# A change to a kernel

A Trainium2 kernel in raw Bass for eight cores. Each change is traced through the code before it is run; then its result is given, and at the end why.

## The inputs

From the reference program:

~~~python
kernel_name = 'mk_seq_preln_d1_jaxref_1024_0b9fb0'
def setup_inputs(seed: int = 0):
    np.random.seed(seed)
    _w = jnp.asarray
    def _L0_attn_setup():
        import jax, jax.numpy as jnp
        import numpy as np
        D_MODEL = 1024
        NUM_HEADS = 16
        HEAD_DIM = D_MODEL // NUM_HEADS
        BATCH = 4
        SEQ = 2048
        def circulant(x, c, b):
            d = c.shape[0]
            y = jnp.fft.irfft(jnp.fft.rfft(x, axis=-1) * jnp.fft.rfft(c), n=d, axis=-1)
            return y + b
        key = jax.random.key(seed)
        ks = jax.random.split(key, 9)
        scale = 1.0 / np.sqrt(D_MODEL)
        inp = {'x': jax.random.normal(ks[0], (BATCH, SEQ, D_MODEL), dtype=jnp.float32), 'wq_c': jax.random.normal(ks[1], (D_MODEL,), dtype=jnp.float32) * scale, 'wq_b': jnp.zeros((D_MODEL,), dtype=jnp.float32), 'wk_c': jax.random.normal(ks[2], (D_MODEL,), dtype=jnp.float32) * scale, 'wk_b': jnp.zeros((D_MODEL,), dtype=jnp.float32), 'wv_c': jax.random.normal(ks[3], (D_MODEL,), dtype=jnp.float32) * scale, 'wv_b': jnp.zeros((D_MODEL,), dtype=jnp.float32), 'wo_c': jax.random.normal(ks[4], (D_MODEL,), dtype=jnp.float32) * scale, 'wo_b': jnp.zeros((D_MODEL,), dtype=jnp.float32)}
        return inp
    _L0_attn_in = _L0_attn_setup()
    def _L0_ffn_setup():
        import jax, jax.numpy as jnp
        import numpy as np
        B, S, D = (1, 2048, 1024)
        E, K, F = (8, 2, 1408)
        NS = 2
        SCALE = 2.5
        def _swiglu_mlp(x, wg, wu, wd):
            return jax.nn.silu(x @ wg) * (x @ wu) @ wd
        key = jax.random.key(seed)
        ks = jax.random.split(key, 8)
        s = 0.02
        return {'hidden_states': jax.random.normal(ks[0], (B, S, D), jnp.float32), 'gate_w': jax.random.normal(ks[1], (E, D), jnp.float32) * s, 'w_gate': jax.random.normal(ks[2], (E, D, F), jnp.float32) * s, 'w_up': jax.random.normal(ks[3], (E, D, F), jnp.float32) * s, 'w_down': jax.random.normal(ks[4], (E, F, D), jnp.float32) * s, 'sw_gate': jax.random.normal(ks[5], (D, F * NS), jnp.float32) * s, 'sw_up': jax.random.normal(ks[6], (D, F * NS), jnp.float32) * s, 'sw_down': jax.random.normal(ks[7], (F * NS, D), jnp.float32) * s}
    _L0_ffn_in = _L0_ffn_setup()
    _d = {
        "L0_attn_x": _L0_attn_in["x"],
        "L0_attn_wq_c": _L0_attn_in["wq_c"],
        "L0_attn_wq_b": _L0_attn_in["wq_b"],
        "L0_attn_wk_c": _L0_attn_in["wk_c"],
        "L0_attn_wk_b": _L0_attn_in["wk_b"],
        "L0_attn_wv_c": _L0_attn_in["wv_c"],
        "L0_attn_wv_b": _L0_attn_in["wv_b"],
        "L0_attn_wo_c": _L0_attn_in["wo_c"],
        "L0_attn_wo_b": _L0_attn_in["wo_b"],
        "L0_ffn_gate_w": _L0_ffn_in["gate_w"],
        "L0_ffn_w_gate": _L0_ffn_in["w_gate"],
        "L0_ffn_w_up": _L0_ffn_in["w_up"],
        "L0_ffn_w_down": _L0_ffn_in["w_down"],
        "L0_ffn_sw_gate": _L0_ffn_in["sw_gate"],
        "L0_ffn_sw_up": _L0_ffn_in["sw_up"],
        "L0_ffn_sw_down": _L0_ffn_in["sw_down"],
    }
    _x0 = _d["L0_attn_x"]
    _d["L0_attn_x"] = jax.random.normal(jax.random.fold_in(jax.random.key(seed), 1), (4, 4096, 1024), dtype=_x0.dtype)
    del _x0
    return _d
~~~

## The kernel

This version passes the check below. Parts that the changes do not touch are left out, as marked.

~~~python
import numpy as np
import ml_dtypes
from contextlib import ExitStack
import concourse.bass as bass
import concourse.mybir as mybir
from concourse.bass_utils import run_bass_kernel_spmd
F32 = mybir.dt.float32
BF16 = mybir.dt.bfloat16
U32 = mybir.dt.uint32
I32 = mybir.dt.int32
AF = mybir.ActivationFunctionType
ALU = mybir.AluOpType
AX = mybir.AxisListType
SEQ, OWN, D = 4096, 2048, 1024
NDT = 8
NH, HD, NPAIR = 16, 64, 8
NTF, NTO = 32, 16
NCH = 4
E, F, FS = 8, 1408, 2816
NFT, NFS = 11, 22
EPS = 1e-5
PJOBS = 44
NG = 8
TS = 256
NSUB = TS // 128
NT = (2 * OWN + E * (TS - 1)) // TS
TPE = OWN // TS
TILE = [i // 2 + (i % 2) * ((NT + 1) // 2) for i in range(NT)]
GU_CUT = [(0, 4), (4, 4), (8, 3)]
DN_CUT = [(0, 6), (6, 5)]
NSTEP = NPAIR * NCH
NUNIT = 32 * NSTEP
NPJ = PJOBS * NPAIR
TURN_AT = 6
NXG = 8
DW = D + 32
NSWG = 5
def proj_order():
    for g in range(NG):
        if g < NCH:
            yield g
        yield 4 + g
        yield from range(12 + 4 * g, 16 + 4 * g)
PROJ = list(proj_order())
def fill_jobs():
    for tt in range(4):
        for half in range(2):
            yield "out", tt, half, 8, 4
    yield "stat", 0, 0, 30, 1
    yield "norm", 0, 0, 30, 1
    yield "rows", 0, 0, 60, 1
    for tt in range(4):
        yield "turn", tt, 0, 8, 1
# ... lines 54 to 67 left out
FILL = list(fill_jobs())
BANKED = ("out", "turn", "logit", "rank", "gate", "up", "down")
NFILL = sum(j[0] in BANKED for j in FILL)
FILL_NO = {j[:3]: sum(x[0] in BANKED for x in FILL[:i]) for i, j in enumerate(FILL)}
def fill_value(cc, kind, a=0, b=0):
    return NFILL * cc + FILL_NO[kind, a, b] + 1
def slot_value(cc, kind, a=0, b=0):
    return NPJ + fill_value(cc, kind, a, b)
def paced(costs, units, first, last):
    upto, m, spent, total = [], 0, 0, sum(costs)
    for u in range(units):
        while m < len(costs) and spent < total * (u + 1 - first) / (last - first):
            spent += costs[m]
            m += 1
        upto.append(m)
    return upto
PROJ_UPTO = paced([4 if j < 12 else 1 for j in PROJ for _ in range(8)], 32, 0, 32)
FILL_UPTO = paced([c for _, _, _, n, c in FILL for _ in range(n)], 256, TURN_AT + 2, 250)
assert PROJ_UPTO[-1] == 8 * PJOBS and FILL_UPTO[-1] == sum(j[3] for j in FILL)
def fill_at(u):
    lo, hi = FILL_UPTO[u - 1] if u else 0, FILL_UPTO[u]
    steps, ends, at = [], [], 0
    for i, (_, _, _, n, _) in enumerate(FILL):
        steps += [(i, k) for k in range(n) if lo <= at + k < hi]
        at += n
        if (n and lo < at <= hi) or (not n and lo < at <= hi):
            ends.append(i)
    return steps, ends
FILL_AT = [fill_at(u) for u in range(256)]
FILL_ENDS = [[FILL[i] for i in ends] for _, ends in FILL_AT]
def banks_begun(n, kt):
    c, p = n // NPAIR, n % NPAIR
    if c == 0:
        return min(NPJ, PJOBS * (p + 1) + -(-PROJ_UPTO[kt] // 8))
    at, begun = 0, 0
    for kind, _, _, k, _ in FILL:
        if kind in BANKED and at < FILL_UPTO[32 * p + kt]:
            begun += 1
        at += k
    return NPJ + NFILL * (c - 1) + begun
def build_program():
    nc = bass.Bass("TRN2", target_bir_lowering=False)
    xf = nc.dram_tensor("xf", [SEQ, D], F32, kind="ExternalInput").ap()
    cq = nc.dram_tensor("cq", [D, D], F32, kind="ExternalInput").ap()
    ck = nc.dram_tensor("ck", [D, D], F32, kind="ExternalInput").ap()
    cv = nc.dram_tensor("cv", [D, D], F32, kind="ExternalInput").ap()
    co = nc.dram_tensor("co", [D, D], F32, kind="ExternalInput").ap()
    bT = nc.dram_tensor("bT", [128, 4 * NDT], F32, kind="ExternalInput").ap()
    bo = nc.dram_tensor("bo", [128, D], F32, kind="ExternalInput").ap()
    gwT = nc.dram_tensor("gwT", [D, E], F32, kind="ExternalInput").ap()
    wgu = [nc.dram_tensor(f"wgu{k}", [E * 128, 2 * NDT * n * 128], F32, kind="ExternalInput").ap()
           for k, (f0, n) in enumerate(GU_CUT)]
    wdn = [nc.dram_tensor(f"wdn{k}", [E * 128, n * D], F32, kind="ExternalInput").ap()
           for k, (f0, n) in enumerate(DN_CUT)]
    swgu_f = nc.dram_tensor("swgu", [NFS, 128, 2 * NDT * 128], F32, kind="ExternalInput").ap()
    swdn_f = nc.dram_tensor("swdn", [4, 128, NFS * 256], F32, kind="ExternalInput").ap()
    swgu = nc.dram_tensor("swgub", [NFS, 128, 2 * NDT * 128], BF16, kind="Internal").ap()
    swdn = nc.dram_tensor("swdnb", [4, 128, NFS * 256], BF16, kind="Internal").ap()
    kd = nc.dram_tensor("kd", [NPAIR, 128, SEQ], BF16, kind="Internal").ap()
    vd = nc.dram_tensor("vd", [NPAIR, 128, 32 * 130], BF16, kind="Internal").ap()
    qd = nc.dram_tensor("qd", [NPAIR, 128, OWN], BF16, kind="Internal").ap()
    out = nc.dram_tensor("out", [OWN, D], F32, kind="ExternalOutput").ap()
    xs = nc.dram_tensor("xs", [E * OWN, DW], BF16, kind="Internal").ap()
    xr = xf.rearrange("(t p) d -> t p d", p=128)
    outr = out.rearrange("(t p) d -> t p d", p=128)
    with ExitStack() as ctx:
        En = ctx.enter_context
        def sem(name):
            return En(nc.semaphore(name))
        consts = En(nc.sbuf_tensor("consts", [128, 8], F32))
        C_EPS = consts[:, 0:1]
        C_NHALF = consts[:, 1:2]
        C_EIGHTH = consts[:, 3:4]
        C_M12 = consts[:, 4:5]
        identB = En(nc.sbuf_tensor("identB", [128, 128], BF16))
        before = En(nc.sbuf_tensor("before", [128, 128], BF16))
        onesB = En(nc.sbuf_tensor("onesB", [128, 128], BF16))
        biasT = En(nc.sbuf_tensor("biasT", [128, 4 * NDT], F32))
        gw_sb = En(nc.sbuf_tensor("gw_sb", [128, NDT, E], BF16))
        mv1 = En(nc.sbuf_tensor("mv1", [128, NTF, 2], F32))
        ln1 = En(nc.sbuf_tensor("ln1", [128, NTF], F32))
        rs1 = En(nc.sbuf_tensor("rs1", [128, NTF], F32))
        nm1 = En(nc.sbuf_tensor("nm1", [128, NTF], F32))
        rev8 = En(nc.sbuf_tensor("rev8", [128, E], F32))
        region = En(nc.sbuf_tensor("region", [128, E], F32))
        eidx = En(nc.sbuf_tensor("eidx", [128, E], F32))
        ones8 = En(nc.sbuf_tensor("ones8", [128, E], F32))
        tsk = En(nc.sbuf_tensor("tsk", [128, TPE], F32))
        tidx = En(nc.sbuf_tensor("tidx", [128, NT], F32))
        prow = En(nc.sbuf_tensor("prow", [128, NSUB], F32))
        pint = En(nc.sbuf_tensor("pint", [128, 1], I32))
        sel = [En(nc.sbuf_tensor(f"sel{k}", [128, NTO, E], F32)) for k in range(2)]
        posf = [En(nc.sbuf_tensor(f"posf{k}", [128, NTO], F32)) for k in range(2)]
        wtok = [En(nc.sbuf_tensor(f"wtok{k}", [128, NTO], F32)) for k in range(2)]
        pos_i = En(nc.sbuf_tensor("pos_i", [128, NTO, 2], U32))
        tokf = En(nc.sbuf_tensor("tokf", [128, NTO], F32))
        widx = En(nc.sbuf_tensor("widx", [128, NT], U32))
        xidx = En(nc.sbuf_tensor("xidx", [128, NT, NSUB], U32))
        lg = En(nc.sbuf_tensor("lg", [128, NTO, E], F32))
        rka = En(nc.sbuf_tensor("rka", [128, NTO, E], F32))
        rkb = En(nc.sbuf_tensor("rkb", [128, NTO, E], F32))
        rm = [En(nc.sbuf_tensor(f"rm{k}", [128, NTO], F32)) for k in range(4)]
        ez = lg
        mask = En(nc.sbuf_tensor("mask", [128, NTO, E], BF16))
        cum = En(nc.sbuf_tensor("cum", [128, NTO + 1, E], BF16))
        te = [En(nc.sbuf_tensor(f"te{k}", [128, E], F32)) for k in range(4)]
        tk = En(nc.sbuf_tensor("tk", [128, E, TPE], F32))
        again = En(nc.sbuf_tensor("again", [128, NT], F32))
        onehot = En(nc.sbuf_tensor("onehot", [128, NT, E], F32))
        padf = En(nc.sbuf_tensor("padf", [128, NT, NSUB], F32))
        wrow8 = En(nc.sbuf_tensor("wrow8", [128, 3 * E], F32))
        wrow = En(nc.sbuf_tensor("wrow", [128, 4], F32))
        oidx = En(nc.sbuf_tensor("oidx", [128, NXG], U32))
        ti = [En(nc.sbuf_tensor(f"ti{k}", [128, NT], F32)) for k in range(5)]
        st6 = En(nc.sbuf_tensor("st6", [128, 4, 12], F32))
        mv = En(nc.sbuf_tensor("mv", [128, NTO, 2], F32))
        lnv = En(nc.sbuf_tensor("lnv", [128, NTO], F32))
        rs2 = En(nc.sbuf_tensor("rs2", [128, NTO], F32))
        nm2 = En(nc.sbuf_tensor("nm2", [128, NTO], F32))
        spot = (nc.sbuf_base + 63) // 64 * 64
        def place(name, shape, dt):
            nonlocal spot
            t = nc.alloc_sbuf_tensor_at(name, shape, dt, offset=spot)
            size = 4 if dt == F32 else 2
            for n in shape[1:]:
                size *= n
            spot += size
            return t
        core_at = spot
        QTp = [place(f"QTp{i}", [128, OWN], BF16) for i in range(2)]
        KTp = [place(f"KTp{i}", [128, SEQ], BF16) for i in range(2)]
        Vp = [place(f"Vp{i}", [128, 32, 130], BF16) for i in range(2)]
        PT = place("PT", [128, 4, 1024], BF16)
        outT = [place(f"outT{i}", [128, NPAIR, 512], BF16) for i in range(2)]
        orow = place("orow", [128, 2, 4, 128], BF16)
        rinv = place("rinv", [128, 2, 2, 4], F32)
        core_end = spot
        xnT = place("xnT", [128, NDT, SEQ], BF16)
        cqp = [place(f"cqp{i}", [128, NDT, 128], BF16) for i in range(2)]
        ckp = [place(f"ckp{i}", [128, NDT, 128], BF16) for i in range(2)]
        cvp = [place(f"cvp{i}", [128, NDT, 128], BF16) for i in range(2)]
        xst_at = spot
        xst = place("xst", [128, 12, D], F32)
        xnst = place("xnst", [128, 4, D], BF16)
        assert spot <= 229344, spot
        spot = xst_at
        zero = place("zero", [128, 8 * DW], BF16)
        spot = core_end
        co_sb = place("co_sb", [128, NDT, D], BF16)
        bo_sb = place("bo_sb", [128, D], F32)
# ... lines 218 to 223 left out
        ghs = place("ghs", [128, 2, 512], BF16)
        sst_at = spot
        sst = [place(f"sst{i}", [128, 2, 256], F32) for i in range(4)]
        x1c_at = spot
        x1c = place("x1c", [128, 4, D], F32)
        shared_end = spot
        assert spot <= 229344, spot
        egu, edn = [[], []], [[], []]
        spot = core_at
        for k, (f0, n) in enumerate(GU_CUT):
            egu[0].append(place(f"egu0{k}", [128, 2, NDT, n * 128], BF16))
        for k, (f0, n) in enumerate(DN_CUT):
            edn[0].append(place(f"edn0{k}", [128, n, D], BF16))
        assert spot <= core_end
        spot = core_end
        for k, (f0, n) in enumerate(GU_CUT):
            egu[1].append(place(f"egu1{k}", [128, 2, NDT, n * 128], BF16))
        for k, (f0, n) in enumerate(DN_CUT):
            edn[1].append(place(f"edn1{k}", [128, n, D], BF16))
        xeT = [place(f"xeT{i}", [128, NDT, TS], BF16) for i in range(2)]
        eprod = [place(f"eprod{i}", [128, NFT, TS], BF16) for i in range(2)]
        egs = place("egs", [128, 2, TS], BF16)
        yst = [place(f"yst{i}", [128, D], F32) for i in range(4)]
        xg = [place(f"xg{s}", [128, DW], BF16) for s in range(NXG)]
        assert spot - (NXG - 4) * 2 * DW <= x1c_at and spot <= shared_end, (spot, x1c_at)
        psS = [En(nc.psum_tensor(f"psS{i}", [128, 1024], F32)) for i in range(2)]
        psO = En(nc.psum_tensor("psO", [128, 1024], F32))
        psP = [En(nc.psum_tensor(f"psP{i}", [128, 512], F32)) for i in range(2)]
        psPb = [psP[i][:].bitcast(BF16) for i in range(2)]
        psOv = psO[:].rearrange("p (h x) -> p h x", x=512)[:, :, 0:260].rearrange(
            "p h (q e) -> p h q e", e=65)
        psT = [psS[i // 2][:, 512 * (i % 2):512 * (i % 2) + 512].bitcast(BF16) for i in range(4)]
        psGU = [psS[i // 2][:, 512 * (i % 2):512 * (i % 2) + 512] for i in range(4)]
        psD = [psO[:, 512 * i:512 * i + 512] for i in range(2)]
        set_up = sem("set_up")
        bias_in, gw_in = sem("bias_in"), sem("gw_in")
        xa_in = [sem(f"xa_in{i}") for i in range(3)]
        var1, rs1_ok, nm1_ok, norm1, tr1 = sem("var1"), sem("rs1_ok"), sem("nm1_ok"), sem("norm1"), sem("tr1")
        xnt_v, xnt_s = sem("xnt_v"), sem("xnt_s")
        v_ones, zero_ok = sem("v_ones"), sem("zero_ok")
        wq_in = [sem(f"wq_in{i}") for i in range(2)]
        wk_in = [sem(f"wk_in{i}") for i in range(2)]
        wv_in = [sem(f"wv_in{i}") for i in range(2)]
        proj, fill, slot_ev = sem("proj"), sem("fill"), sem("slot_ev")
# ... lines 268 to 272 left out
        sh_cast = sem("sh_cast")
        co_in, bo_in, x_in, bo_add = sem("co_in"), sem("bo_in"), sem("x_in"), sem("bo_add")
        vstep = sem("vstep")
        var_ok, rs_ok, norm2 = sem("var_ok"), sem("rs_ok"), sem("norm2")
        logit_ok, exp_ok, mask_ok = sem("logit_ok"), sem("exp_ok"), sem("mask_ok")
        pos_ok, w_ok, sc_st, xs_zero = sem("pos_ok"), sem("w_ok"), sem("sc_st"), sem("xs_zero")
        swg_in = [sem(f"swg_in{i}") for i in range(NSWG)]
        swd_in = [sem(f"swd_in{i}") for i in range(2)]
        th_ok = sem("th_ok")
        acc_st = sem("acc_st")
        sst_st = [sem(f"sst_st{i}") for i in range(4)]
        tab_ok, row_ok = sem("tab_ok"), sem("row_ok")
        egu_in = [[sem(f"egu_in{b}{k}") for k in range(len(GU_CUT))] for b in range(2)]
        edn_in = [[sem(f"edn_in{b}{k}") for k in range(len(DN_CUT))] for b in range(2)]
        xg_in = [sem(f"xg_in{s}") for s in range(NXG)]
        xtr, xe_ev = sem("xtr"), sem("xe_ev")
        g_mm, u_mm, g_silu, prod_ev = sem("g_mm"), sem("u_mm"), sem("g_silu"), sem("prod_ev")
        down, y_ev = sem("down"), sem("y_ev")
        y_st = [sem(f"y_st{i}") for i in range(4)]
        NZERO = E * OWN // 1024
        LAST = NCH - 1
        blk = En(nc.Block())
        @blk.gpsimd
        def _(e):
            e.memset(consts[:, 0:1], EPS)
            e.memset(consts[:, 1:2], -0.5)
            e.memset(consts[:, 3:4], 0.125)
            e.memset(consts[:, 4:5], -12.0)
            def load_pair(p):
                cols = slice(128 * p, 128 * (p + 1))
                if p >= 2:
                    e.wait_ge(proj, PJOBS * (p - 1))
                e.dma_start(out=cqp[p % 2][:], in_=cq.rearrange("(t p) n -> p t n", p=128)[:, :, cols]
                            ).then_inc(wq_in[p % 2], 16)
                e.dma_start(out=ckp[p % 2][:], in_=ck.rearrange("(t p) n -> p t n", p=128)[:, :, cols]
                            ).then_inc(wk_in[p % 2], 16)
                e.dma_start(out=cvp[p % 2][:], in_=cv.rearrange("(t p) n -> p t n", p=128)[:, :, cols]
                            ).then_inc(wv_in[p % 2], 16)
# ... lines 311 to 329 left out
            for i in range(TPE):
                e.memset(tsk[:, i:i + 1], float(TS * i))
            for i in range(NT):
                e.memset(tidx[:, i:i + 1], float(TILE[i]))
            for T in range(NTO):
# ... lines 335 to 347 left out
            def add_bo(cc):
                e.wait_ge(x_in, 16 * (cc + 1))
                for tt in range(4):
                    e.tensor_tensor(x1c[:, tt, :], x1c[:, tt, :], bo_sb[:], ALU.add).then_inc(bo_add, 1)
            def scatter(cc):
                e.wait_ge(pos_ok, cc + 1)
                e.wait_ge(w_ok, 2 * cc + 2)
                if cc == 0:
                    e.wait_ge(xs_zero, 16 * NZERO)
                for tt in range(4):
                    for k in range(2):
                        e.indirect_dma_start(
                            out=xs, out_offset=bass.IndirectOffsetOnAxis(ap=pos_i[:, 4 * cc + tt, k:k + 1], axis=0),
                            in_=xn2r[:, tt, :], in_offset=None).then_inc(sc_st, 16)
            e.wait_ge(bo_in, 16)
            add_bo(0)
            for cc in range(LAST):
                scatter(cc)
                add_bo(cc + 1)
                for q in range(4):
                    for pr in range(2):
                        k = 2 * q + pr
                        e.wait_ge(slot_ev, slot_value(cc, "down", q, pr))
                        if k == 0:
                            e.wait_ge(acc_st, 16 * (cc + 1))
                        e.dma_start(out=outr[4 * cc + 2 * pr:4 * cc + 2 * pr + 2, :, 256 * q:256 * q + 256].rearrange("t p d -> p t d"),
                                    in_=sst[k % 4][:], accum_op=ALU.add).then_inc(sst_st[k % 4], 16)
            last_row = e.to_reg(E * 128 - 1)
            def load_expert_gu(i, k):
                f0, n = GU_CUT[k]
                if i >= 2:
                    e.wait_ge(u_mm, NFT * (i - 2) + f0 + n)
                e.indirect_dma_start(
                    out=egu[i % 2][k][:].rearrange("p a t f -> p (a t f)"), out_offset=None, in_=wgu[k],
                    in_offset=bass.IndirectOffsetOnAxis(ap=widx[:, i:i + 1], axis=0),
                    bounds_check=last_row, oob_is_err=False).then_inc(egu_in[i % 2][k], 16)
            def load_expert_dn(i, k):
                if i >= 2:
                    e.wait_ge(down, 2 * NSUB * (i - 1))
                e.indirect_dma_start(
                    out=edn[i % 2][k][:].rearrange("p f d -> p (f d)"), out_offset=None, in_=wdn[k],
                    in_offset=bass.IndirectOffsetOnAxis(ap=widx[:, i:i + 1], axis=0),
                    bounds_check=last_row, oob_is_err=False).then_inc(edn_in[i % 2][k], 16)
            def load_tokens(i):
                for s in range(NSUB):
                    m = NSUB * i + s
                    if m >= NXG:
                        e.wait_ge(xtr, m - NXG + 1)
                        e.wait_ge(row_ok, m - NXG + 1)
                    e.indirect_dma_start(
                        out=xg[m % NXG][:], out_offset=None, in_=xs,
                        in_offset=bass.IndirectOffsetOnAxis(ap=xidx[:, i, s:s + 1], axis=0)).then_inc(xg_in[m % NXG], 16)
            last_token = e.to_reg(OWN - 1)
            def add_rows(i):
                if i == 0:
                    e.wait_ge(acc_st, 16 * NCH)
                    for k in range(4):
                        e.wait_ge(sst_st[k], 16 * 2 * LAST)
                else:
                    for r in range(NSUB * (i - 1), NSUB * i):
                        e.wait_ge(y_st[r % 4], 16 * (r // 4 + 1))
                for r in range(NSUB * i, NSUB * (i + 1)):
                    e.wait_ge(y_ev, 2 * (r + 1))
                    e.indirect_dma_start(
                        out=out, out_offset=bass.IndirectOffsetOnAxis(ap=oidx[:, r % NXG:r % NXG + 1], axis=0),
                        in_=yst[r % 4][:], in_offset=None, bounds_check=last_token, oob_is_err=False,
                        compute_op=ALU.add).then_inc(y_st[r % 4], 16)
            scatter(LAST)
            e.wait_ge(tab_ok, 1)
            e.wait_ge(pv, NUNIT)
            e.wait_ge(fill, fill_value(LAST, "out", 3, 1))
            for k in range(len(GU_CUT)):
                load_expert_gu(0, k)
            for k in range(len(DN_CUT)):
                load_expert_dn(0, k)
            load_expert_gu(1, 0)
            e.wait_ge(tab_ok, 2)
            e.wait_ge(sc_st, 16 * 8 * NCH)
            e.wait_ge(slot_ev, slot_value(LAST, "up", NFS - 1))
            for i in range(4):
                e.wait_ge(sst_st[i], 16 * 2 * LAST)
            load_tokens(0)
            load_tokens(1)
            for k in range(1, len(GU_CUT)):
                load_expert_gu(1, k)
            load_expert_dn(1, 0)
            e.wait_ge(fill, fill_value(LAST, "down", 2, 1))
            load_expert_dn(1, 1)
            e.wait_ge(acc_st, 16 * NCH)
            load_tokens(2)
            load_tokens(3)
            for i in range(2, NT):
                if 4 <= i + 2 < NT:
                    load_tokens(i + 2)
                for k in range(len(GU_CUT)):
                    load_expert_gu(i, k)
                add_rows(i - 2)
                for k in range(len(DN_CUT)):
                    load_expert_dn(i, k)
            add_rows(NT - 2)
            add_rows(NT - 1)
            for i in range(4):
                e.wait_ge(y_st[i], 16 * ((NT * NSUB + 3 - i) // 4))
        @blk.sync
        def _(e):
            for g in range(NG):
                if g >= 3:
                    e.wait_ge(norm1, 4 * (g - 2))
                e.dma_start(out=xst[:, (4 * g) % 12:(4 * g) % 12 + 4, :],
                            in_=xr[4 * g:4 * g + 4].rearrange("t p d -> p t d")).then_inc(xa_in[g % 3], 16)
            for p in range(NPAIR):
                e.wait_ge(slot_ev, PJOBS * (p + 1))
                e.dma_start(out=kd[p], in_=KTp[p % 2][:]).then_inc(kv_st[p % 2], 16)
                e.dma_start(out=vd[p], in_=Vp[p % 2][:].rearrange("p a b -> p (a b)")).then_inc(kv_st[p % 2], 16)
                e.dma_start(out=qd[p], in_=QTp[p % 2][:]).then_inc(kv_st[p % 2], 16)
                if p == 0:
                    e.wait_ge(zero_ok, 1)
                for k in range(2 * p, 2 * p + 2):
                    e.dma_start(out=xs[1024 * k:1024 * (k + 1)].rearrange("(p r) d -> p (r d)", p=128),
                                in_=zero[:]).then_inc(xs_zero, 16)
            def load_kv(n):
                c, p, b = n // NPAIR, n % NPAIR, n % 2
                if c == 1:
                    e.wait_ge(kv_st[b], 48 * 4)
                e.wait_ge(pv, 32 * (n - 1))
                e.dma_start(out=KTp[b][:], in_=kd[p]).then_inc(kv_in[b], 16)
                e.dma_start(out=Vp[b][:].rearrange("p a b -> p (a b)"), in_=vd[p]).then_inc(kv_in[b], 16)
                e.dma_start(out=QTp[b][:, 512 * c:512 * c + 512], in_=qd[p][:, 512 * c:512 * c + 512]
                            ).then_inc(kv_in[b], 16)
            def load_x(cc):
                e.dma_start(out=x1c[:], in_=xr[4 * cc:4 * cc + 4].rearrange("t p d -> p t d")).then_inc(x_in, 16)
            def load_swg(cc, f):
                k = NFS * cc + f
                if k >= NSWG:
                    e.wait_ge(fill, fill_value((k - NSWG) // NFS, "up", (k - NSWG) % NFS))
                e.dma_start(out=swg[k % NSWG][:].rearrange("p a t f -> p (a t f)"), in_=swgu[f]
                            ).then_inc(swg_in[k % NSWG], 16)
            def load_swd(cc, q):
                k = 4 * cc + q
                if k >= 2:
                    e.wait_ge(fill, fill_value((k - 2) // 4, "down", (k - 2) % 4, 1))
                e.dma_start(out=swd[k % 2][:].rearrange("p f d -> p (f d)"), in_=swdn[q]).then_inc(swd_in[k % 2], 16)
            def first_loads(cc):
                for f in range(NSWG):
                    load_swg(cc, f)
                for q in range(2):
                    load_swd(cc, q)
            def after_job(cc, kind, a, b):
                if kind == "rows" and cc < LAST:
                    e.wait_ge(slot_ev, slot_value(cc, "out", 3, 1))
                    e.dma_start(out=outr[4 * cc:4 * cc + 4].rearrange("t p d -> p t d"), in_=x1c[:]).then_inc(acc_st, 16)
                if kind == "wts" and cc < LAST:
                    e.wait_ge(norm2, 4 * (cc + 1))
                    e.wait_ge(acc_st, 16 * (cc + 1))
                    load_x(cc + 1)
                if kind == "up" and a + NSWG < NFS:
                    load_swg(cc, a + NSWG)
                if kind == "down" and b == 1 and a < 2:
                    load_swd(cc, a + 2)
# ... lines 507 to 524 left out
            e.wait_ge(slot_ev, slot_value(LAST, "down", 3, 1))
            e.dma_start(out=outr[4 * LAST:4 * LAST + 4].rearrange("t p d -> p t d"), in_=x1c[:]).then_inc(acc_st, 16)
            e.wait_ge(acc_st, 16 * NCH)
        @blk.tensor
        def _(e):
            free_at = [None, None]
            begun = 0
            def take_bank():
                nonlocal begun
                b = begun % 2
                if free_at[b]:
                    e.wait_ge(*free_at[b])
                begun += 1
                free_at[b] = (slot_ev, begun)
                return b
            e.wait_ge(set_up, 4)
            bank = 0
            def project(p, m):
# ... lines 543 to 553 left out
                if j < 4:
                    ins = e.matmul(pj[:], cqp[b][:, dt, :], xnT[:, dt, j * 512:(j + 1) * 512],
                                   start=(dt == 0), stop=(dt == NDT - 1))
                elif j < 12:
                    kc = j - 4
                    ins = e.matmul(pj[:], ckp[b][:, dt, :], xnT[:, dt, kc * 512:(kc + 1) * 512],
# ... lines 560 to 567 left out
            def project_group(g):
                nonlocal first
                e.wait_ge(xnt_v, 2 * (g + 1))
                e.wait_ge(xnt_s, 2 * (g + 1))
                while first < 8 * PJOBS and PROJ[first // 8] in ((g,) if g < NCH else ()) + (4 + g,) + tuple(
                        range(12 + 4 * g, 16 + 4 * g)):
                    project(0, first)
                    first += 1
# ... lines 576 to 587 left out
            def values(u):
                n, kt = u // 32, u % 32
                e.wait_ge(ex, u + 1)
                if kt == 0 and n >= 1:
                    e.wait_ge(o_rows, n)
                for h in range(2):
                    for qb in range(4):
                        ins = e.matmul(psO[:, 512 * h + 65 * qb:512 * h + 65 * qb + 65],
                                       PT[:, u % 4, 512 * h + 128 * qb:512 * h + 128 * qb + 128],
                                       Vp[n % 2][:, kt, 65 * h:65 * h + 65],
                                       start=(kt == 0 and qb == 0), stop=(kt == 31), skip_group_check=True)
                ins.then_inc(pv, 1)
            def turn_rows(n):
                b = begun % 2
                e.wait_ge(o_rows, n + 1)
                e.wait_ge(*free_at[b])
                for qb in range(4):
                    ins = e.transpose(psPb[b][:, 128 * qb:128 * qb + 128], orow[:, n % 2, qb, :], identB[:])
                ins.then_inc(turned, 1)
                free_at[b] = (turn_ev, n + 1)
            def fill_step(cc, i, k):
# ... lines 609 to 645 left out
                elif kind == "rank":
                    tt = k // 2
                    T = 4 * cc + tt
# ... lines 649 to 702 left out
            def token_tiles(i):
                for s in range(NSUB):
                    m = NSUB * i + s
                    e.wait_ge(xg_in[m % NXG], 16 * (m // NXG + 1))
                    if m >= 2:
                        e.wait_ge(xe_ev, m - 1)
                    else:
                        e.wait_ge(*free_at[m % 2])
                    for dt in range(NDT):
                        ins = e.transpose(psPb[m % 2][:, dt * 128:(dt + 1) * 128],
                                          xg[m % NXG][:, dt * 128:(dt + 1) * 128], identB[:])
                    ins.then_inc(xtr, 1)
            token_tiles(0)
            e.wait_ge(ex, NUNIT)
            for i in range(NT):
                b, lvl = i % 2, 16 * (i // 2 + 1)
                e.wait_ge(xe_ev, NSUB * (i + 1))
                for k, (f0, nf) in enumerate(GU_CUT):
                    e.wait_ge(egu_in[b][k], lvl)
# ... lines 722 to 743 left out
                for s in range(NSUB):
                    for half in range(2):
                        n = 2 * (NSUB * i + s) + half
                        if n >= 2:
                            e.wait_ge(y_ev, n - 1)
                        for f in range(NFT):
                            k = 0 if f < DN_CUT[1][0] else 1
# ... lines 751 to 756 left out
            def columns_out(t):
                e.wait_ge(tr1, t + 1)
                e.activation(xnT[:, :, t * 128:(t + 1) * 128],
                             psT[t % 4].rearrange("p (dt c) -> p dt c", c=128), AF.Copy).then_inc(xnt_s, 1)
# ... lines 761 to 817 left out
        def _(e):
            nstep = 0
            def step(ins):
                nonlocal nstep
                nstep += 1
                ins.then_inc(vstep, 1)
                e.wait_ge(vstep, nstep)
            def wide(ap, like):
                return bass.broadcast_tensor_aps(like, ap)[1]
            taken = 0
            def project_out(p, i):
# ... lines 829 to 840 left out
                if j < 4:
                    e.tensor_scalar(QTp[b][:, j * 512:(j + 1) * 512], pj[:], biasT[:, p:p + 1],
                                    None, ALU.add).then_inc(slot_ev, 1)
                elif j < 12:
                    kc = j - 4
                    e.tensor_scalar(KTp[b][:, kc * 512:(kc + 1) * 512], pj[:],
                                    biasT[:, NDT + p:NDT + p + 1], None, ALU.add).then_inc(slot_ev, 1)
                else:
                    e.tensor_copy(Vp[b][:, j - 12, :].rearrange("p (a b) -> p a b", b=65)[:, :, 0:64],
                                  pj[:, 0:128].rearrange("p (a b) -> p a b", b=64)).then_inc(slot_ev, 1)
                taken += 1
            def group_out(g):
                for t in (4 * g, 4 * g + 2):
                    e.wait_ge(tr1, t + 1)
                    e.tensor_copy(xnT[:, :, t * 128:(t + 1) * 128],
                                  psT[t % 4].rearrange("p (dt c) -> p dt c", c=128)).then_inc(xnt_v, 1)
            def first_pair_out(g):
                for _ in range(6 if g < NCH else 5):
                    project_out(0, taken)
            for g in range(NG):
# ... lines 861 to 869 left out
                e.scalar_tensor_tensor(nm1[:, Ts], mv1[:, Ts, 0], -1.0, rs1[:, Ts], ALU.mult,
                                       ALU.mult).then_inc(nm1_ok, 1)
                if g >= 1:
                    group_out(g - 1)
# ... lines 874 to 878 left out
            def normalise(n):
                e.wait_ge(pv, (n + 1) * 32)
                e.reciprocal(rinv[:, n % 2], psOv[:, :, :, 64]).then_inc(o_inv, 1)
                e.wait_ge(o_inv, n + 1)
                if n >= 2:
                    e.wait_ge(turned, n - 1)
                o = psOv[:, :, :, 0:64]
                r = wide(rinv[:, n % 2].rearrange("p h (q o) -> p h q o", o=1), o)
                e.tensor_tensor(orow[:, n % 2].rearrange("p q (h d) -> p h q d", d=64), o, r,
                                ALU.mult).then_inc(o_rows, 1)
            def columns_out(n, bank):
                c, p = n // NPAIR, n % NPAIR
                e.wait_ge(turned, n + 1)
                if c >= 2 and p == 0:
                    e.wait_ge(fill, fill_value(c - 2, "out", 3, 1))
                e.tensor_scalar(outT[c % 2][:, p, :], psPb[bank][:, 0:512],
                                biasT[:, 2 * NDT + p:2 * NDT + p + 1], None, ALU.add).then_inc(turn_ev, 1)
            def route_choose(cc, ps):
                Ts = slice(4 * cc, 4 * cc + 4)
                a, b = rka[:, Ts, :], rkb[:, Ts, :]
                def per(ap):
                    return wide(ap[:, Ts].rearrange("p (t o) -> p t o", o=1), a)
                def row(ap):
                    return wide(ap[:].rearrange("p (o e) -> p o e", o=1), a)
# ... lines 903 to 918 left out
                T = 4 * cc + 3
                e.tensor_tensor(cum[:, T + 1, :], cum[:, T, :], mask[:, T, :], ALU.add).then_inc(mask_ok, 1)
                e.tensor_tensor(ez[:, Ts, :], lg[:, Ts, :], per(rm[0]), ALU.subtract).then_inc(logit_ok, 1)
                e.tensor_tensor(rm[3][:, Ts], rm[2][:, Ts], rm[0][:, Ts], ALU.subtract).then_inc(logit_ok, 1)
            def route_place(cc, ps):
# ... lines 924 to 927 left out
                e.tensor_tensor(a, wide(region[:].rearrange("p (o e) -> p o e", o=1), a),
                                ps[:, 0:32].rearrange("p (t e) -> p t e", e=E), ALU.add).then_inc(slot_ev, 1)
                e.wait_ge(slot_ev, slot_value(cc, "rank"))
                for k in range(2):
# ... lines 932 to 960 left out
            def tile_table():
# ... lines 962 to 969 left out
                step(e.tensor_scalar(ti[0][:, 0:1], upto[:, 7:8], -1.0, None, ALU.add))
                step(e.tensor_scalar(ti[1][:], tidx[:], ti[0][:, 0:1], None, ALU.min))
                step(e.tensor_tensor(again[:], tidx[:], ti[1][:], ALU.is_gt))
                yield
                def per_tile(ap):
                    return wide(ap[:].rearrange("p (i o) -> p i o", o=1), a)
                def per_expert(ap):
                    return wide(ap[:].rearrange("p (o e) -> p o e", o=1), a)
                step(e.tensor_tensor(a, per_expert(upto), per_tile(ti[1]), ALU.is_le))
                step(e.reduce_sum(ti[2][:], a, axis=AX.X))
                step(e.tensor_tensor(b, a, per_expert(ntile), ALU.mult))
                step(e.reduce_sum(ti[3][:], b, axis=AX.X))
                step(e.tensor_scalar(ti[4][:], ti[2][:], 128.0, prow[:, 0:1], ALU.mult, ALU.add))
                step(e.tensor_tensor(ti[0][:, 2:NT], ti[2][:, 2:NT], ti[2][:, 0:NT - 2], ALU.is_equal))
                step(e.scalar_tensor_tensor(ti[4][:, 2:NT], ti[0][:, 2:NT], float(E * 128), ti[4][:, 2:NT],
                                            ALU.mult, ALU.add))
                e.tensor_copy(widx[:], ti[4][:]).then_inc(tab_ok, 1)
                yield
                step(e.tensor_tensor(ti[3][:], ti[1][:], ti[3][:], ALU.subtract))
                step(e.tensor_tensor(onehot[:], per_expert(eidx), per_tile(ti[2]), ALU.is_equal))
                step(e.tensor_tensor(b, onehot[:], per_expert(cnt), ALU.mult))
                e.wait_ge(tab_ok, 1)
                step(e.reduce_sum(ti[4][:], b, axis=AX.X))
                step(e.tensor_scalar(ti[4][:], ti[4][:], -1.0, None, ALU.add))
                step(e.tensor_scalar(ti[3][:], ti[3][:], float(TS), None, ALU.mult))
                step(e.scalar_tensor_tensor(ti[3][:], again[:], float(OWN), ti[3][:], ALU.mult, ALU.add))
                yield
                tis = bo_sb[:, 512:512 + NT * NSUB].rearrange("p (i s) -> p i s", s=NSUB)
                for s in range(NSUB):
                    step(e.tensor_scalar(tis[:, :, s], ti[3][:], prow[:, s:s + 1], None, ALU.add))
                    step(e.tensor_tensor(padf[:, :, s], tis[:, :, s], ti[4][:], ALU.is_gt))
                    step(e.tensor_tensor(tis[:, :, s], tis[:, :, s], ti[4][:], ALU.min))
                    step(e.scalar_tensor_tensor(tis[:, :, s], ti[2][:], float(OWN), tis[:, :, s], ALU.mult, ALU.add))
                step(e.tensor_scalar(padf[:], padf[:], float(OWN), None, ALU.mult))
                e.tensor_copy(xidx[:], tis).then_inc(tab_ok, 1)
            rest = tile_table()
            def after_job(cc, kind, a, b):
# ... lines 1007 to 1012 left out
                if kind == "out":
                    e.wait_ge(bo_add, 4 * cc + a + 1)
                    x1 = x1c[:, a, b * 512:(b + 1) * 512]
                    e.tensor_tensor(x1, x1, ps[:], ALU.add).then_inc(slot_ev, 1)
                    e.wait_ge(slot_ev, slot_value(cc, kind, a, b))
                    step(e.bn_stats(st6[:, a, 6 * b:6 * b + 6], x1))
                    if b == 1:
                        e.bn_aggr(mv[:, 4 * cc + a, :], st6[:, a, :]).then_inc(var_ok, 1)
                elif kind == "norm":
                    e.wait_ge(rs_ok, 2 * cc + 2)
                    step(e.scalar_tensor_tensor(nm2[:, Ts], mv[:, Ts, 0], -1.0, rs2[:, Ts], ALU.mult, ALU.mult))
                    if cc >= 1:
                        e.wait_ge(sc_st, 16 * 8 * cc)
                    for tt in range(4):
                        T = 4 * cc + tt
                        e.tensor_scalar(xn2r[:, tt, 0:D], x1c[:, tt, :], rs2[:, T:T + 1], nm2[:, T:T + 1],
                                        ALU.mult, ALU.add).then_inc(norm2, 1)
                elif kind == "turn":
                    e.tensor_copy(xn2T[:, :, a * 128:(a + 1) * 128],
                                  psb.rearrange("p (dt c2) -> p dt c2", c2=128)).then_inc(slot_ev, 1)
                elif kind == "logit":
                    route_choose(cc, ps)
                elif kind == "rank":
                    route_place(cc, ps)
                elif kind == "wts":
                    route_weigh(cc)
                elif kind == "gate":
                    e.wait_ge(th_ok, NFS * cc + a + 1)
                    e.scalar_tensor_tensor(ghs[:, a % 2, :], gth[:, a % 2, :], 1.0, ps[:], ALU.add,
                                           ALU.mult).then_inc(slot_ev, 1)
                elif kind == "up":
                    e.wait_ge(slot_ev, slot_value(cc, "gate", a))
                    e.scalar_tensor_tensor(sprod[:, a, :], ghs[:, a % 2, :], 0.5, ps[:], ALU.mult,
                                           ALU.mult).then_inc(slot_ev, 1)
                elif kind == "down":
                    k = 2 * a + b
                    if cc == LAST:
                        x1 = x1c[:, 2 * b:2 * b + 2, 256 * a:256 * a + 256]
                        e.tensor_tensor(x1, x1, ps[:].rearrange("p (t d) -> p t d", d=256), ALU.add).then_inc(slot_ev, 1)
                    else:
                        if cc or k >= 4:
                            e.wait_ge(sst_st[k % 4], 16 * (2 * cc + k // 4))
                        e.tensor_copy(sst[k % 4][:], ps[:].rearrange("p (t d) -> p t d", d=256)).then_inc(slot_ev, 1)
                if cc == LAST and kind == "up" and a >= 8:
                    next(rest, None)
            for n in range(NSTEP):
                c, p = n // NPAIR, n % NPAIR
# ... lines 1060 to 1075 left out
                after_job(LAST, kind, a, b)
            for _ in rest:
                pass
            def token_columns(i):
                for s in range(NSUB):
                    m = NSUB * i + s
                    e.wait_ge(xtr, m + 1)
                    if i >= 2:
                        e.wait_ge(u_mm, NFT * (i - 1))
                    elif m == 0:
                        for k in range(4):
                            e.wait_ge(sst_st[k], 16 * 2 * LAST)
                    e.tensor_copy(xeT[i % 2][:, :, s * 128:(s + 1) * 128],
                                  psPb[m % 2].rearrange("p (dt c2) -> p dt c2", c2=128)).then_inc(xe_ev, 1)
                    x = xg[m % NXG]
                    parts = x[:, D:D + 24].rearrange("p (k e) -> p k e", e=E)
                    step(e.tensor_tensor(wrow8[:].rearrange("p (k e) -> p k e", e=E), parts,
                                         wide(onehot[:, i:i + 1, :], parts), ALU.mult))
                    step(e.reduce_sum(wrow[:, m % 4:m % 4 + 1], wrow8[:], axis=AX.X))
                    e.scalar_tensor_tensor(oidx[:, m % NXG:m % NXG + 1], x[:, D + 24:D + 25], padf[:, i, s:s + 1],
                                           x[:, D + 28:D + 29], ALU.add, ALU.add).then_inc(row_ok, 1)
            token_columns(0)
            for i in range(NT):
                b = i % 2
                for f in range(NFT):
                    j = NFT * i + f
                    if f == 0 and i >= 2:
                        e.wait_ge(down, 2 * NSUB * (i - 1))
                    e.wait_ge(g_silu, j + 1)
                    e.wait_ge(u_mm, j + 1)
                    e.tensor_tensor(eprod[b][:, f, :], egs[:, j % 2, :], psGU[(2 * j + 1) % 4][:, 0:TS],
                                    ALU.mult).then_inc(prod_ev, 1)
                if i + 1 < NT:
                    token_columns(i + 1)
                for s in range(NSUB):
                    r = NSUB * i + s
                    if r >= 4:
                        e.wait_ge(y_st[r % 4], 16 * (r // 4))
                    for half in range(2):
                        n = 2 * r + half
                        e.wait_ge(down, n + 1)
                        e.tensor_scalar(yst[r % 4][:, half * 512:(half + 1) * 512], psD[n % 2],
                                        wrow[:, r % 4:r % 4 + 1], None, ALU.mult).then_inc(y_ev, 1)
    return nc
def _circulant(c):
    c = np.asarray(c, np.float32)
    idx = (np.arange(D)[None, :] - np.arange(D)[:, None]) % D
    return np.ascontiguousarray(c[idx])
def _biasT(b):
    return np.ascontiguousarray(np.asarray(b, np.float32).reshape(NDT, 128).T)
def _gate_up(g, u, f0, n):
    fs = slice(f0 * 128, (f0 + n) * 128)
    both = np.stack([g[..., fs], u[..., fs]], axis=-3)
    both = both.reshape(both.shape[:-2] + (NDT, 128, n * 128))
    both = np.moveaxis(both, -2, -4)
    return np.ascontiguousarray(both.reshape(both.shape[:-4] + (128, 2 * NDT * n * 128)))
def make_inputs(inputs):
    x = np.ascontiguousarray(np.asarray(inputs["L0_attn_x"], np.float32))
    wg, wu, wd, sg, su, sd = (np.asarray(inputs["L0_ffn_" + n], np.float32) for n in (
        "w_gate", "w_up", "w_down", "sw_gate", "sw_up", "sw_down"))
    base = {
# ... lines 1137 to 1140 left out
        "bT": np.ascontiguousarray(np.concatenate(
            [_biasT(inputs["L0_attn_wq_b"]), _biasT(inputs["L0_attn_wk_b"]),
             _biasT(inputs["L0_attn_wv_b"]), _biasT(inputs["L0_attn_wo_b"])],
            axis=1)),
        "bo": np.ascontiguousarray(np.broadcast_to(np.asarray(inputs["L0_attn_wo_b"], np.float32), (128, D))),
        "gwT": np.ascontiguousarray(
# ... lines 1147 to 1157 left out
    for core in range(8):
# ... lines 1159 to 1161 left out
        m["xf"] = np.ascontiguousarray(
            np.concatenate([xb[h * OWN:(h + 1) * OWN],
                            xb[(1 - h) * OWN:(2 - h) * OWN]], axis=0))
        in_maps.append(m)
    return in_maps
def kernel(**inputs):
    nc = build_program()
    in_maps = make_inputs(inputs)
    res = run_bass_kernel_spmd(nc, in_maps, core_ids=list(range(8)))
    y = np.empty((4, SEQ, D), np.float32)
    for core in range(8):
        b, h = core // 2, core % 2
        y[b, h * OWN:(h + 1) * OWN] = res.results[core]["out"]
    return y
~~~

## The check

Each version is built for the chip and then run in the instruction-level simulator with its race detector on. The run must end, and the outputs must be finite and agree with the reference within bounds. A version can fail by a data race, a semaphore race, a deadlock, NaN or inf, wrong values, a read of memory that it has not written, or a refusal by the build. The simulator fills memory that was never written with NaN and refuses most reads of bytes that still belong to an earlier tile.

## Change 1, to the kernel above

~~~diff
--- before.py
+++ after.py
@@ -32,6 +32,7 @@
 NUNIT = 32 * NSTEP
 NPJ = PJOBS * NPAIR
 TURN_AT = 6
+NY = 6
 NXG = 8
 DW = D + 32
 NSWG = 5
@@ -176,8 +177,8 @@
         onehot = En(nc.sbuf_tensor("onehot", [128, NT, E], F32))
         padf = En(nc.sbuf_tensor("padf", [128, NT, NSUB], F32))
         wrow8 = En(nc.sbuf_tensor("wrow8", [128, 3 * E], F32))
-        wrow = En(nc.sbuf_tensor("wrow", [128, 4], F32))
-        oidx = En(nc.sbuf_tensor("oidx", [128, NXG], U32))
+        wrow = En(nc.sbuf_tensor("wrow", [128, NXG], F32))
+        oidx = En(nc.sbuf_tensor("oidx", [128, 2 * NY], U32))
         ti = [En(nc.sbuf_tensor(f"ti{k}", [128, NT], F32)) for k in range(5)]
         st6 = En(nc.sbuf_tensor("st6", [128, 4, 12], F32))
         mv = En(nc.sbuf_tensor("mv", [128, NTO, 2], F32))
@@ -246,6 +247,8 @@
         yst = [place(f"yst{i}", [128, D], F32) for i in range(4)]
         xg = [place(f"xg{s}", [128, DW], BF16) for s in range(NXG)]
         assert spot - (NXG - 4) * 2 * DW <= x1c_at and spot <= shared_end, (spot, x1c_at)
+        yst += [place(f"yst{i}", [128, D], F32) for i in range(4, NY)]
+        assert spot <= 229344, spot
         psS = [En(nc.psum_tensor(f"psS{i}", [128, 1024], F32)) for i in range(2)]
         psO = En(nc.psum_tensor("psO", [128, 1024], F32))
         psP = [En(nc.psum_tensor(f"psP{i}", [128, 512], F32)) for i in range(2)]
@@ -288,7 +291,7 @@
         xtr, xe_ev = sem("xtr"), sem("xe_ev")
         g_mm, u_mm, g_silu, prod_ev = sem("g_mm"), sem("u_mm"), sem("g_silu"), sem("prod_ev")
         down, y_ev = sem("down"), sem("y_ev")
-        y_st = [sem(f"y_st{i}") for i in range(4)]
+        y_st = [sem(f"y_st{i}") for i in range(NY)]
         NZERO = E * OWN // 1024
         LAST = NCH - 1
         blk = En(nc.Block())
@@ -405,13 +408,13 @@
                         e.wait_ge(sst_st[k], 16 * 2 * LAST)
                 else:
                     for r in range(NSUB * (i - 1), NSUB * i):
-                        e.wait_ge(y_st[r % 4], 16 * (r // 4 + 1))
+                        e.wait_ge(y_st[r % NY], 16 * (r // NY + 1))
                 for r in range(NSUB * i, NSUB * (i + 1)):
                     e.wait_ge(y_ev, 2 * (r + 1))
                     e.indirect_dma_start(
-                        out=out, out_offset=bass.IndirectOffsetOnAxis(ap=oidx[:, r % NXG:r % NXG + 1], axis=0),
-                        in_=yst[r % 4][:], in_offset=None, bounds_check=last_token, oob_is_err=False,
-                        compute_op=ALU.add).then_inc(y_st[r % 4], 16)
+                        out=out, out_offset=bass.IndirectOffsetOnAxis(ap=oidx[:, r % (2 * NY):r % (2 * NY) + 1], axis=0),
+                        in_=yst[r % NY][:], in_offset=None, bounds_check=last_token, oob_is_err=False,
+                        compute_op=ALU.add).then_inc(y_st[r % NY], 16)
             scatter(LAST)
             e.wait_ge(tab_ok, 1)
             e.wait_ge(pv, NUNIT)
@@ -441,13 +444,15 @@
                     load_tokens(i + 2)
                 for k in range(len(GU_CUT)):
                     load_expert_gu(i, k)
-                add_rows(i - 2)
+                if i >= 3:
+                    add_rows(i - 3)
                 for k in range(len(DN_CUT)):
                     load_expert_dn(i, k)
+            add_rows(NT - 3)
             add_rows(NT - 2)
             add_rows(NT - 1)
-            for i in range(4):
-                e.wait_ge(y_st[i], 16 * ((NT * NSUB + 3 - i) // 4))
+            for i in range(NY):
+                e.wait_ge(y_st[i], 16 * ((NT * NSUB + NY - 1 - i) // NY))
         @blk.sync
         def _(e):
             for g in range(NG):
@@ -1091,8 +1096,8 @@
                     parts = x[:, D:D + 24].rearrange("p (k e) -> p k e", e=E)
                     step(e.tensor_tensor(wrow8[:].rearrange("p (k e) -> p k e", e=E), parts,
                                          wide(onehot[:, i:i + 1, :], parts), ALU.mult))
-                    step(e.reduce_sum(wrow[:, m % 4:m % 4 + 1], wrow8[:], axis=AX.X))
-                    e.scalar_tensor_tensor(oidx[:, m % NXG:m % NXG + 1], x[:, D + 24:D + 25], padf[:, i, s:s + 1],
+                    step(e.reduce_sum(wrow[:, m % NXG:m % NXG + 1], wrow8[:], axis=AX.X))
+                    e.scalar_tensor_tensor(oidx[:, m % (2 * NY):m % (2 * NY) + 1], x[:, D + 24:D + 25], padf[:, i, s:s + 1],
                                            x[:, D + 28:D + 29], ALU.add, ALU.add).then_inc(row_ok, 1)
             token_columns(0)
             for i in range(NT):
@@ -1109,13 +1114,15 @@
                     token_columns(i + 1)
                 for s in range(NSUB):
                     r = NSUB * i + s
-                    if r >= 4:
-                        e.wait_ge(y_st[r % 4], 16 * (r // 4))
+                    if r >= NY:
+                        e.wait_ge(y_st[r % NY], 16 * (r // NY))
+                    elif r == 4:
+                        e.wait_ge(acc_st, 16 * NCH)
                     for half in range(2):
                         n = 2 * r + half
                         e.wait_ge(down, n + 1)
-                        e.tensor_scalar(yst[r % 4][:, half * 512:(half + 1) * 512], psD[n % 2],
-                                        wrow[:, r % 4:r % 4 + 1], None, ALU.mult).then_inc(y_ev, 1)
+                        e.tensor_scalar(yst[r % NY][:, half * 512:(half + 1) * 512], psD[n % 2],
+                                        wrow[:, r % NXG:r % NXG + 1], None, ALU.mult).then_inc(y_ev, 1)
     return nc
 def _circulant(c):
     c = np.asarray(c, np.float32)
~~~

### Trace

1. The diff, hunk by hunk.
- `NY = 6` is a new module constant.
- `wrow` goes from 4 to `NXG` = 8 columns, and `oidx` from 8 to 12.
- `yst4` and `yst5` are placed after the last `xg`, with a new assert on `spot`.
- `y_st` goes from 4 semaphores to 6.
- `add_rows` indexes `y_st` and `yst` by `r % 6`, and `oidx` by `r % 12`.
- The gpsimd loop runs `add_rows(i - 3)` instead of `add_rows(i - 2)`. A tail call `add_rows(NT - 3)` is added, and the closing waits cover 6 semaphores.
- `token_columns` writes `wrow[m % 8]` and `oidx[m % 12]`.
- The Vector evacuation waits `y_st[r % 6]` for r >= 6, and `acc_st` at r == 4.

2. Constants. NT = (4096 + 8*255)//256 = 6136//256 = 23, so there are 46 row blocks, r = 0..45. `add_rows` is called for 0..19 in the loop (i = 3..22), then for 20, 21 and 22. Each tile is covered exactly once, in order.

3. Space. From `core_at`, the core buffers take 8192+16384+16640+8192+16384+2048+64 = 67904 bytes. The first phase adds 65536+12288+49152+8192 = 135168. Its assert therefore needs core_at <= 229344-203072 = 26272.

The expert phase after `core_end`, up to the end of `xg`, is 67584+8192+11264+1024+16384+16896 = 121344. The two new `yst` bring it to 129536. The new assert needs core_at <= 31904, which is weaker than the first-phase bound.

The question is whether `wrow` and `oidx` push `core_at` past 26272. They grow by 32 raw bytes. The printed small tensors sum to about 8.6 KB in the new version. `nc.sbuf_base` also depends on any starting reserve. With the 16 KiB descriptor reserve, `core_at` is near 25.1 KB, leaving about 1.1 KB. Without it there is far more room. Lines 218 to 223 are left out, so the second phase cannot be summed exactly, but growth of at most 64 bytes there is slight.

4. What lies under the new `yst`? They cover offsets 121344..129536 from `core_end`. The unchanged assert puts `x1c_at` at or above 112896, because `spot - (NXG - 4) * 2 * DW` is 112896. The exact value depends on left-out lines. The buffers those lines must hold, sized from their uses (`xn2T` 8192, `xn2r` 8448, `gth` 2048, `sprod` 22528, five `swg` 20480, two `swd` 22528), put `x1c` near 114944..131328. The new slots then lie inside `x1c`.

Its last reader is sync's final `in_=x1c[:]`, which raises `acc_st` to 64. Vector reaches r = 4 in tile 2 and executes `e.wait_ge(acc_st, 16 * NCH)`, which is 64, before the first write to `yst[4]`. The write to `yst[5]` at r = 5 follows on the same queue. 64 is the full total of the four DMAs, so no partial count can meet it. If `x1c_at` were higher and `sst` reached under a slot, `token_columns(0)` has already waited for `sst_st[k]` at 16*2*LAST. The earlier x1c users (gpsimd `add_bo`, `load_x`) precede the Vector adds through `bo_add`. Those adds precede the final store through `slot_ev`.

5. Reuse of `yst`. At r = 6 Vector waits `y_st[0] >= 16`, the completion of r = 0. At r = 20 it waits `y_st[2] >= 48`, met by rows 2, 8 and 14. At r = 45 it waits `y_st[3] >= 112`, met by rows 3, 9, ..., 39, seven rows. Each is exactly the row six back in that slot. The scatter reads its slot after `y_ev` reaches 2(r+1), both halves.

6. Can different DMAs meet one `y_st` level? The Trainium skill's DMA page warns that two in-flight DMAs sharing a semaphore can fill each other's count. `add_rows(i)` first waits for both rows of tile i-1: `y_st[r % NY], 16 * (r // NY + 1)`. Rows r and r+6 are three tiles apart, so the first has landed before the second is issued. The closing waits use (51-i)//6: i = 0 gives 8 (rows 0..42), i = 3 gives 8 (3..45), i = 4 gives 7 (4..40). All agree with the real counts. The accumulations into `out` also stay serial from tile to tile, and `add_rows(0)` still waits on `acc_st` and `sst_st`.

7. `oidx` with 12 columns. The write for m happens in `token_columns(m // 2)`, run during tile m//2 - 1 before that tile's evacuations. For m = 20 (tile 10), Vector has evacuated rows up to 17, and row 17 waited for row 11. The former occupant is row 8, waited for when row 14 was evacuated. For m = 21 the occupant is row 9, waited for at row 15. At m = 12 the occupant is row 0, waited for at row 6, and rows through 9 are already evacuated. An 8-column ring would need row m-8, which this does not cover for m = 20 (row 12). The ring was widened, and 12 columns suffice. The offsets read by gpsimd were written a tile earlier than the `y_ev` it waits on.

8. `wrow` with 8 columns. `token_columns(i + 1)` writes 2i+2 and 2i+3 before rows 2i and 2i+1 are read, so four entries are live, fewer than 8. The reduction is fenced by `step`, which waits on `vstep`. Write and read both use `% NXG`. The scalar operand is a [128,1] fp32 column, legal on Vector.

9. Does delaying `add_rows` remove an ordering that another load used? Formerly gpsimd waited for tile i-2's `y_ev` before `load_expert_dn(i)`. That load has its own `e.wait_ge(down, 2 * NSUB * (i - 1))`, for example 32 at i = 9, which covers tiles 0..7 and hence the last user of `edn[1]`. `load_expert_gu` waits on `u_mm` explicitly. `load_tokens` waits on `xtr` and `row_ok` for m-8. No buffer loses its guard.

10. Deadlock. Take Vector at tile 9, r = 18: it needs row 12, tile 6, issued by `add_rows(6)` in gpsimd iteration 9. Before it come `load_tokens(11)` (rows 14 and 15, tile 7's columns), `load_expert_gu(9)` (tile 7's up matmuls) and `load_expert_dn(8)` (down of tile 6), all finished before tile 9 evacuates. `add_rows(6)` then needs `y_ev` 28, tile 6's evacuations, also past. `load_expert_dn(9)` follows and waits for tile 7's downs, which need only earlier evacuations. At the end, r = 45 needs row 39, tile 19, issued in iteration 22. `add_rows(20..22)` comes later, and Vector needs none of those rows. The new `acc_st` wait depends on sync alone, whose store waits for a `slot_ev` that Vector passed before the expert loop. No cycle forms.

11. Left-out parts. Lines 722 to 743 and 751 to 756 (PE) and 761 to 817 are unseen. The printed lines show every use of the changed rings in gpsimd and Vector. Two extra semaphores are small beside the 256 on the core, of which some are reserved.

12. Weighing. No fault was found on any schedule. The riskiest new access is Vector's write of `yst[4]` over `x1c`, closed by `elif r == 4: e.wait_ge(acc_st, 16 * NCH)`. The `oidx` reuse is closed by the per-row `y_st` waits. The remaining doubt is the unseen second-phase layout and a small SBUF growth. The forecast is that the version passes.

Verdict before the run: it passes the check (chance of passing: 90 in 100).

### Result

The version passed the check. It also gave the right result on a Trainium2 chip.

## Why change 1 passed

A near version failed with a data race:

~~~text
RaceCondition: Single-core race (core 0)
WRITE(oidx) without proper synchronization with prior op READ(oidx) that updates y_st0 to 16, but this WRITE only waited on y_st0 >= 0.
Prior Instruction I-490 :  PL DMACopy out=[dt.float32@out_set:[[1024, 2048], [1, 1024]]] in=[dt.float32@yst0_98_set:[[1024, 128], [1, 1024]], dt.uint32@oidx_set:[[8, 128], [1, 1]], R[Pool_val_2047_394]] queue=qPoolDynamic mode=Copy oob_is_err=False cce_op=AluOpType.add single_packet=False ant_dge_precooked=False  update:S[y_st0]+=16
[cut]
~~~

From that version to this one:

~~~diff
--- before.py
+++ after.py
@@ -179,5 +179,5 @@
         wrow8 = En(nc.sbuf_tensor("wrow8", [128, 3 * E], F32))
         wrow = En(nc.sbuf_tensor("wrow", [128, NXG], F32))
-        oidx = En(nc.sbuf_tensor("oidx", [128, NXG], U32))
+        oidx = En(nc.sbuf_tensor("oidx", [128, 2 * NY], U32))
         ti = [En(nc.sbuf_tensor(f"ti{k}", [128, NT], F32)) for k in range(5)]
         st6 = En(nc.sbuf_tensor("st6", [128, 4, 12], F32))
@@ -413,5 +413,5 @@
                     e.wait_ge(y_ev, 2 * (r + 1))
                     e.indirect_dma_start(
-                        out=out, out_offset=bass.IndirectOffsetOnAxis(ap=oidx[:, r % NXG:r % NXG + 1], axis=0),
+                        out=out, out_offset=bass.IndirectOffsetOnAxis(ap=oidx[:, r % (2 * NY):r % (2 * NY) + 1], axis=0),
                         in_=yst[r % NY][:], in_offset=None, bounds_check=last_token, oob_is_err=False,
                         compute_op=ALU.add).then_inc(y_st[r % NY], 16)
@@ -1098,5 +1098,5 @@
                                          wide(onehot[:, i:i + 1, :], parts), ALU.mult))
                     step(e.reduce_sum(wrow[:, m % NXG:m % NXG + 1], wrow8[:], axis=AX.X))
-                    e.scalar_tensor_tensor(oidx[:, m % NXG:m % NXG + 1], x[:, D + 24:D + 25], padf[:, i, s:s + 1],
+                    e.scalar_tensor_tensor(oidx[:, m % (2 * NY):m % (2 * NY) + 1], x[:, D + 24:D + 25], padf[:, i, s:s + 1],
                                            x[:, D + 28:D + 29], ALU.add, ALU.add).then_inc(row_ok, 1)
             token_columns(0)
~~~

The weakest place is the reuse of an `oidx` column. Vector writes column m in `token_columns(i + 1)`, before evacuating tile i, while the scatter DMA of an earlier row may still be reading that column. The `y_st` waits made for earlier evacuations protect it.

When column m is written, Vector has evacuated up to row m-3 (even m) or m-4 (odd m). With `if r >= NY` and NY = 6, it has therefore waited for rows through m-9 or m-10. A ring of `2 * NY` = 12 columns needs row m-12, which is always covered. For m = 12, the `y_st[0] >= 16` wait made before row 6 closes it.

The near version kept `m % NXG`, eight columns. There m = 8 overwrites column 0 during tile 3, when only rows 0 to 5 have been evacuated and no `y_st` wait has run. The message says exactly that: the prior read raises `y_st0` to 16, and the write "only waited on y_st0 >= 0".

In the kernel before the change eight columns sufficed because the `r >= 4` waits covered rows through m-7 or m-8. The rule is a count taken from the code, and the message confirms it.

The trace in hindsight. The forecast was right. Step 7 decided it: it listed which rows had been waited for at the writes of m = 12, 20 and 21, and noted that eight columns fail at m = 20, since row 12 is uncovered. The near version's run shows the first such case, m = 8 against row 0.



Steps 3 and 4 rested on left-out lines and an assumed reserve for the layout. The pass settles that the build accepts the space and that the checker found no race on the new `yst` slots.

To carry over. When a staging ring is deepened and its wait moves later, recheck every other ring that relied on the same wait, such as an index ring written ahead of the evacuation, by counting which rows have been waited for at its own write.
